# A change to a kernel

A Trainium2 kernel in raw Bass. Each change is traced through the code before it is run; then its result is given, and at the end why.

## The inputs

The reference program's inputs, by name, type and shape:

~~~text
x: float32 [4096, 128]
adj: float32 [4096, 4096]
L0_gnn_W: float32 [128, 128]
L0_gnn_B: float32 [128]
L1_gnn_gat_W: float32 [3, 128, 128]
L1_gnn_gat_a: float32 [3, 256, 1]
L1_gnn_edge_Wih: float32 [384, 128]
L1_gnn_edge_Whh: float32 [384, 128]
L1_gnn_edge_bih: float32 [384]
L1_gnn_edge_bhh: float32 [384]
L1_gnn_node_Wih: float32 [384, 128]
L1_gnn_node_Whh: float32 [384, 128]
L1_gnn_node_bih: float32 [384]
L1_gnn_node_bhh: float32 [384]
~~~

## The kernel

This version passes the check below. Parts that the changes do not touch are left out, as marked.

~~~python
from contextlib import ExitStack
import concourse.bass as bass
from concourse import mybir
F32 = mybir.dt.float32
BF16 = mybir.dt.bfloat16
FP8 = mybir.dt.float8e4
U32 = mybir.dt.uint32
I32 = mybir.dt.int32
U8 = mybir.dt.uint8
ALU = mybir.AluOpType
ACT = mybir.ActivationFunctionType
AX = mybir.AxisListType.X
P = 128
# ... lines 14 to 17 left out
CAND = 8 * SEG
SLOTS = 16
CHUNKS = 5
# ... lines 21 to 23 left out
RKEY, RROW, RSLOT, RVAL = 0, 1, 2, 3
REC = 4
RECS = REC * CHUNKS + 1
HEADS = 3
ROW = P + 3
HALF = P // 2
HALF_EDGES = EDGES // 2
WINDOWS = 6
EPS = 1e-5
BIG = 9e15
FP8_ONE = 56
class Chain:
    def __init__(self, eng, sem):
        self.eng, self.sem, self.n = eng, sem, 0
# ... lines 38 to 40 left out
    def mark(self, ins):
        self.n += 1
        ins.then_inc(self.sem, 1)
    def wait(self):
        self.eng.wait_ge(self.sem, self.n)
    def link(self, ins):
        self.mark(ins)
        self.wait()
# ... lines 49 to 74 left out
def spread(ap, axis, shape):
    return ap.unsqueeze(axis).broadcast_to(shape)
# ... lines 77 to 83 left out
        def sb(name, shape, dt, ctx=root):
            return ctx.enter_context(nc.sbuf_tensor(name, shape, dt))
        def ps(name, shape, dt, ctx=root):
            return ctx.enter_context(nc.psum_tensor(name, shape, dt))
        def sem(name, ctx):
            return root.enter_context(nc.semaphore(name))
# ... lines 90 to 99 left out
        m["before"] = sb("before", [P, P], F32)
        m["own"] = sb("own", [P, 1], F32)
        m["first"] = sb("first", [P, 1], F32)
# ... lines 103 to 176 left out
        dve.tensor_scalar(m["first"][:, :], m["own"][:, :], float(HALF), float(HALF_EDGES), ALU.is_ge, ALU.mult)\
# ... lines 178 to 181 left out
def extract(nc, ctx, sb, ps, sem, m, x_d, adj_d):
# ... lines 183 to 185 left out
    S = sb("S", [P, 2, CHUNKS + 1, P], F32, ctx)
# ... lines 187 to 221 left out
    s_dist = sem("s_dist", ctx)
# ... lines 223 to 257 left out
    def _(pool):
# ... lines 259 to 266 left out
        def step(t, b, h):
            if not early(t, 2):
# ... lines 269 to 273 left out
                for c in range(CHUNKS):
                    at = RROW * CHUNKS + c
# ... lines 276 to 298 left out
    def _(dve):
        ch = Chain(dve, s_v)
        def step(t, b, h):
# ... lines 302 to 308 left out
            shape = [P, CHUNKS, CAND]
# ... lines 310 to 336 left out
            if scanned or packed:
                ch.wait()
# ... lines 339 to 341 left out
            if scanned:
# ... lines 343 to 345 left out
                ch.wait()
                dve.sem_inc(s_cnt, 1)
            if packed:
                ch.wait()
# ... lines 350 to 356 left out
            ch.wait()
# ... lines 358 to 364 left out
            if packed:
                ch.wait()
# ... lines 367 to 371 left out
                ch.mark(dve.tensor_scalar(pay[:, b, BASE:BASE + 1], psB[:, 0:1], m["first"][:, :], None, ALU.add))
# ... lines 373 to 375 left out
            ch.wait()
# ... lines 377 to 382 left out
            if packed:
                ch.wait()
# ... lines 385 to 388 left out
            ch.wait()
# ... lines 390 to 394 left out
            if scanned:
                dve.wait_ge(s_dist, t + 1)
                dve.sem_inc(s_gv, 1)
                dve.tensor_scalar(Q[:, :], Q[:, :], half[:, :], None, ALU.is_lt)
                ch.wait()
# ... lines 400 to 417 left out
    def _(act):
# ... lines 419 to 431 left out
        def keep(t, g):
# ... lines 433 to 436 left out
            act.activation(m["maskT"][:, 8 * g:8 * g + 8, bass.ds(t * P, P)],
                           psT[:, g % 2, :].rearrange("p (j i) -> p j i", i=P), ACT.Copy,
                           scale=float(FP8_ONE)).then_inc(s_mask, 1)
        def expo(t, b):
            act.wait_ge(s_q, t + 1)
            act.sem_inc(s_ga, 1)
            act.activation(e[:, b, :], q[:, b, :], ACT.Exp, scale=-2.0).then_inc(s_exp, 1)
        def keep_sum(t, b):
# ... lines 445 to 447 left out
            act.activation(m["yT"][:, t, :], psY[:, b, 0:P], ACT.Copy).then_inc(s_y, 1)
        def step(t, b, h):
# ... lines 450 to 457 left out
            if not over(t, NT):
                act.wait_ge(s_mid, t + 1)
                act.sem_inc(s_ga, 1)
                act.activation(Q[:, :], m["iota"][:, :], ACT.Abs, bias=middle[:, :]).then_inc(s_dist, 1)
# ... lines 462 to 464 left out
    def _(pe):
        def turn(t, b, h):
# ... lines 467 to 511 left out
def first_norm(nc, root, ctx, sb, ps, sem, m, d, table_d, padded_d):
    FOUR = 4
# ... lines 514 to 523 left out
    w["H"] = sb("H", [P, NT, P], F32, root)
    w["mv"] = sb("mv_all", [P, NT, 2], F32, root)
    w["rstd"] = sb("rstd", [P, NT], F32, root)
    m["power"] = sb("power", [P, FOUR], F32, root)
    s_var, s_sd, s_pow = sem("s_var", ctx), sem("s_sd", ctx), sem("s_pow", ctx)
# ... lines 529 to 539 left out
    H = w["H"]
# ... lines 541 to 543 left out
    st = sb("st", [P, FOUR, 6], F32, ctx)
    mv = sb("mv", [P, FOUR, 2], F32, ctx)
# ... lines 546 to 569 left out
    s_ch = sem("s_ch2", ctx)
# ... lines 571 to 589 left out
    def _(sp):
        sp.dma_start(w["W0"][:, :], d["L0_gnn_W"]).then_inc(s_w0, 16)
        sp.dma_start(B0[:, :], d["L0_gnn_B"].partition_broadcast(P)).then_inc(s_w0, 16)
        def load(g, b, h):
# ... lines 594 to 596 left out
            sp.dma_start(H[:, bass.ds(g * FOUR, FOUR), :], rows_of(d["x"], g)).then_inc(s_x[b], 16)
        all_groups(sp, load)
        def store(g, b, h):
            sp.wait_ge(s_h, g + 1)
            sp.sem_inc(s_gs, 1)
            sp.dma_start(rows_of(table_d, g), H[:, bass.ds(g * FOUR, FOUR), :]).then_inc(s_tab[b], 16)
# ... lines 603 to 608 left out
    def _(pool):
# ... lines 610 to 614 left out
        pool.memset(m["power"][:, :], -0.5).then_inc(s_pow, 1)
        pool.wait_ge(s_pow, 1)
        def power(g, b, h):
            pool.wait_ge(s_var, g + 1)
            pool.sem_inc(s_gp, 1)
            four = w["rstd"][:, bass.ds(g * FOUR, FOUR)]
            pool.tensor_tensor(four, four, m["power"][:, :], ALU.pow).then_inc(s_sd, 1)
# ... lines 622 to 628 left out
    def _(act):
        def fetch(g, b, h):
# ... lines 631 to 633 left out
            act.activation(yb[:, b, :, :], m["yT"][:, bass.ds(g * FOUR, FOUR), :], ACT.Copy).then_inc(s_yb, 1)
        all_groups(act, fetch)
        def copy(g, b, h):
            act.wait_ge(s_ht, g + 1)
            act.sem_inc(s_ga, 1)
            act.activation(hT[:, bass.ds(g * FOUR, FOUR), :], psM[:, b, :, :], ACT.Copy).then_inc(s_htc, 1)
        all_groups(act, copy)
    @block.tensor
    def _(pe):
# ... lines 643 to 666 left out
        def turn(g, b):
# ... lines 668 to 671 left out
            for j in range(FOUR):
                last = pe.transpose(psM[:, b, j, :], H[:, g * FOUR + j, :], m["ident"][:, :])
# ... lines 674 to 680 left out
        def step(g, b, h):
            turn(g, b)
# ... lines 683 to 689 left out
    def _(dve):
        ch = Chain(dve, s_ch)
# ... lines 692 to 696 left out
        def biased(g, b, h):
            dve.wait_ge(s_x[b], 16 * (h + 1))
            dve.sem_inc(s_gv, 1)
            for j in range(FOUR):
                row = H[:, g * FOUR + j, :]
# ... lines 702 to 704 left out
        def rows(g, b, h, last_one=False):
# ... lines 706 to 709 left out
            four = H[:, bass.ds(g * FOUR, FOUR), :]
# ... lines 711 to 713 left out
            ch.wait()
            dve.sem_inc(s_pre, 1)
            for j in range(FOUR):
                last = dve.bn_stats(st[:, j, :], w["H"][:, g * FOUR + j, :])
            ch.link(last)
            for j in range(FOUR):
                last = dve.bn_aggr(mv[:, j, :], st[:, j, :])
            ch.link(last)
            dve.tensor_copy(w["mv"][:, bass.ds(g * FOUR, FOUR), :], mv[:, :, :])
            dve.tensor_scalar(w["rstd"][:, bass.ds(g * FOUR, FOUR)], mv[:, :, 1], EPS, None, ALU.add)\
                .then_inc(s_var, 1)
# ... lines 725 to 730 left out
        bias = Chain(dve, s_bc)
        dve.wait_ge(s_bl, 16 * len(bias_loads))
        dve.tensor_tensor(bsum[:, :], bi[:, :], bh[:, :], ALU.add)
        bias.link(dve.tensor_tensor(bi[:, :], bi[:, :], bh[:, :], ALU.add))
        for j in range(3):
            bias.link(dve.tensor_copy(parts[:, j, :], bi[:, :]))
            if j < 2:
                bias.link(dve.tensor_tensor(bi[:, :], bi[:, :], parts[:, j, :], ALU.subtract))
# ... lines 739 to 743 left out
        def normalise(g, b, h):
            for j in range(FOUR):
                t = g * FOUR + j
                last = dve.tensor_scalar(w["H"][:, t, :], w["H"][:, t, :], w["mv"][:, t, 0:1],
# ... lines 748 to 750 left out
        for i, (_, key, j) in enumerate(names):
# ... lines 752 to 756 left out
        bias.link(dve.tensor_scalar(w["bias8"][:, :, :], columns, 0.5, None, ALU.mult))
        dve.tensor_copy(w["bias8"][:, :, 2:3], columns[:, :, 2:3])
    return w
def edge_tables(sb, ctx):
    e = {}
    e["idx"] = sb("idx_all", [P, NT, CHUNKS], U32, ctx)
    e["row"] = sb("row_all", [P, NT, WINDOWS], F32, ctx)
# ... lines 764 to 768 left out
def logits(nc, ctx, sb, ps, sem, m, w, e, table_d):
    M9 = 3 * HEADS
    W = 512
    GROUPS, WIDE = 4, 32
# ... lines 773 to 798 left out
    def _(dve):
        ch = Chain(dve, s_c3)
# ... lines 801 to 808 left out
        def record(at):
            return m["rec_all"][:, :, at * CHUNKS:(at + 1) * CHUNKS]
# ... lines 811 to 813 left out
        dve.tensor_scalar(e["row"][:, :, 3:6], record(RROW)[:, :, 2:5], -float(HALF), None, ALU.add)
        dve.tensor_tensor(e["slot"][:, :, :, :], spread(spread(m["iota"][:, 1:SLOTS + 1], 1, [P, CHUNKS, SLOTS]),
                                                        1, [P, NT, CHUNKS, SLOTS]),
                          spread(record(RSLOT), 3, [P, NT, CHUNKS, SLOTS]), ALU.is_equal)
        ch.wait()
        dve.scalar_tensor_tensor(e["idx"][:, :, :], none[:, :, :], -1.0, record(RKEY), ALU.add, ALU.add)
        dve.scalar_tensor_tensor(e["mid"][:, :], e["half"][:, :], 0.5, m["ends"][:, :], ALU.add, ALU.subtract)
        ch.link(dve.tensor_tensor(e["nb"][:, :, :], spread(m["halves"][:, :], 1, [P, NT, SLOTS]),
                                  spread(e["half"][:, :], 2, [P, NT, SLOTS]), ALU.is_lt))
# ... lines 823 to 829 left out
    def _(pe):
# ... lines 831 to 838 left out
        for r in range(ROUNDS):
            for j in range(NT):
                for q in range(GROUPS):
                    at = (r * GROUPS + q) * W
                    last = pe.matmul(psU[q * WIDE:(q + 1) * WIDE, r, :], parts[:, j, :],
                                     m["maskT"][:, j, at:at + W].bitcast(FP8),
# ... lines 845 to 850 left out
    def _(act):
        for r in range(ROUNDS):
            act.wait_ge(s_u, r + 1)
            act.activation(U[:, r, :], psU[:, r, :], ACT.Copy).then_inc(s_uc, 1)
# ... lines 855 to 863 left out
def carve(region):
    at = [0]
    def place(*shape, dt=F32):
        n = 4
        for x in shape:
            n *= x
        ap = region[:, at[0]:at[0] + n].bitcast(dt)
        at[0] += n
        assert at[0] <= region.shape[1]
        if len(shape) == 2:
            return ap.rearrange("p (a b) -> p a b", b=shape[1])
        if len(shape) == 3:
            return ap.rearrange("p (a b c) -> p a b c", b=shape[1], c=shape[2])
        if len(shape) == 4:
            return ap.rearrange("p (a b c e) -> p a b c e", b=shape[1], c=shape[2], e=shape[3])
        return ap
    return place
class Gru:
    def __init__(self, tag, ctx, place, ps, sem, m, w, hb, supT, s_h, s_supc):
        self.m, self.w, self.hb, self.supT = m, w, hb, supT
        self.s_h, self.s_supc = s_h, s_supc
# ... lines 885 to 893 left out
        self.st = place(6)
        self.mv = place(bufs, 2)
# ... lines 896 to 902 left out
        self.s_nsc = sem("s_nsc" + tag, ctx)
# ... lines 904 to 908 left out
        self.s_var = sem("s_var3" + tag, ctx)
        self.s_root = sem("s_root" + tag, ctx)
        self.s_out = sem("s_rows" + tag, ctx)
    def turn_h(self, pe, t, b, landed):
        pe.wait_ge(self.s_h[b], landed)
        if not (isinstance(t, int) and t < 1):
            pe.wait_ge(self.s_nsc, t)
        pe.sem_inc(self.s_gt, 1)
        pe.transpose(self.psH, self.hb[:, b, :], self.m["ident"][:, :]).then_inc(self.s_ht, 1)
    def copy_h(self, act, t, b):
        act.wait_ge(self.s_ht, t + 1)
        act.sem_inc(self.s_ga, 1)
        act.activation(self.hT[:, b, :], self.psH, ACT.Copy).then_inc(self.s_htc, 1)
    def support(self, pe, t, b):
        pe.wait_ge(self.s_supc, t + 1)
        pe.wait_ge(self.s_htc, t + 1)
        pe.sem_inc(self.s_gt, 1)
        for k in range(HEADS):
            last = pe.matmul(self.psN, self.w["gatW"][:, k, :], self.supT[:, b, k + 1, :],
                             start=(k == 0), stop=(k == HEADS - 1))
        last.then_inc(self.s_ns, 1)
    def copy_support(self, act, t, b):
        act.wait_ge(self.s_ns, t + 1)
        act.sem_inc(self.s_ga, 1)
        act.activation(self.nsT[:, b, :], self.psN, ACT.Copy, scale=1.0 / HEADS).then_inc(self.s_nsc, 1)
# ... lines 934 to 944 left out
    def from_supports(self, pe, t, b):
        pe.wait_ge(self.s_nsc, t + 1)
# ... lines 947 to 951 left out
    def tanh_rz(self, act, t, b):
        act.wait_ge(self.s_gru, t + 1)
        act.sem_inc(self.s_ga, 1)
        act.activation(self.g1[:, b, :, :], self.psG[:, b, :, 0:2 * P], ACT.Tanh, scale=0.5).then_inc(self.s_g1, 1)
# ... lines 956 to 959 left out
    def n_input(self, dve, ch, t, b, part):
# ... lines 961 to 966 left out
        elif part == 1:
            ch.wait()
            dve.scalar_tensor_tensor(nn[:, :, :], nn[:, :, :], 0.5, psG[:, :, 2 * P:3 * P],
                                     ALU.mult, ALU.add).then_inc(self.s_nn, 1)
    def blend(self, dve, ch, t, b, landed, part):
        m, w, hb = self.m, self.w, self.hb
        g1, nt, df, oo, st, mv = self.g1[:, b], self.nt[:, b], self.df, self.oo, self.st, self.mv[:, b, :]
        if part == 0:
# ... lines 975 to 977 left out
            ch.mark(dve.tensor_tensor(df[:, :, :], spread(hb[:, b, :], 1, [P, 2, P]), nt[:, :, :], ALU.subtract))
            return
        ch.wait()
        if part == 1:
            ch.mark(dve.scalar_tensor_tensor(df[:, :, :], g1[:, :, P:2 * P], 1.0, df[:, :, :], ALU.add, ALU.mult))
        elif part == 2:
            ch.mark(dve.scalar_tensor_tensor(df[:, :, :], df[:, :, :], 0.5, nt[:, :, :], ALU.mult, ALU.add))
        elif part == 3:
            ch.mark(dve.tensor_tensor(oo[:, :], df[:, 0, :], df[:, 1, :], ALU.add))
        elif part == 4:
            ch.mark(dve.scalar_tensor_tensor(w["H"][:, t, :], oo[:, :], m["rec_all"][:, t, RECS - 1:RECS],
                                             hb[:, b, :], ALU.mult, ALU.add))
        elif part == 5:
            dve.sem_inc(self.s_res, 1)
            ch.mark(dve.bn_stats(st[:, :], w["H"][:, t, :]))
        elif part == 6:
            ch.mark(dve.bn_aggr(mv, st[:, :]))
        elif part == 7:
            dve.tensor_scalar(self.root[:, b, :], mv[:, 1:2], EPS, None, ALU.add).then_inc(self.s_var, 1)
    def power(self, pool, t, b):
        pool.wait_ge(self.s_var, t + 1)
        pool.sem_inc(self.s_gp, 1)
        pool.tensor_tensor(self.root[:, b, :], self.root[:, b, :], self.m["power"][:, 0:1], ALU.pow)\
            .then_inc(self.s_root, 1)
    def normalise(self, dve, t, b):
        dve.wait_ge(self.s_root, t + 1)
        dve.sem_inc(self.s_gv, 1)
        dve.tensor_scalar(self.w["H"][:, t, :], self.w["H"][:, t, :], self.mv[:, b, 0:1], self.root[:, b, :],
                          ALU.subtract, ALU.mult).then_inc(self.s_out, 1)
def attention(nc, ctx, sb, ps, sem, m, w, e, padded_d, out):
    place = carve(m["maskT"][:, :, :].rearrange("p a b -> p (a b)"))
    K4 = HEADS + 1
    C = CHUNKS
    GB = 8
# ... lines 1012 to 1023 stand in the diff
    Q = [place(EDGES // 2).bitcast(BF16) for _ in range(3)]
    EO = place(2, C, HEADS * SLOTS)
    L = place(2, HEADS, SLOTS)
# ... lines 1027 to 1033 left out
    pe3 = place(2, C * HEADS)
    vr = place(2, C * HEADS)
    coef = place(2, C * HEADS)
    supT = place(3, K4, WIDE)
# ... lines 1038 to 1041 left out
    nn = place(2, WIDE)
    nt = place(2, WIDE)
    df = place(2, WIDE)
    both = place(WIDE)
# ... lines 1046 to 1054 stand in the diff
    psM = ps("psM3", [P, 512], F32, ctx)
    psN = ps("psN3", [P, WIDE], F32, ctx)
    psR = ps("psR3", [P, WIDE], F32, ctx)
    psZ = ps("psZ3", [P, WIDE], F32, ctx)
    psI = ps("psI3", [P, WIDE], F32, ctx)
# ... lines 1060 to 1068 stand in the diff
     s_o, s_tr, s_fin, s_var, s_root, s_shift, s_rows) = (sem(n + "4", ctx) for n in names)
    block = ctx.enter_context(nc.Block())
    def value(t, c):
        return m["rec_all"][:, t, RVAL * C + c:RVAL * C + c + 1]
    def chunk_of(v):
        return v if v < SIDE else v - 1
    def landed(t):
        return 16 * C * (t // GB + 1)
    def nth(k, j):
        return 2 * k + j + 1
    def h_of(k):
        a, n = batches[k]
        return hT[:, a:a + n, :].rearrange("p t i -> p (t i)")
    def width(k):
        return batches[k][1] * P
    @block.sync
    def _(sp):
        for k, (a, n) in enumerate(batches):
            sp.wait_ge(s_rows, k + 1)
            sp.dma_start(out[a * P:(a + n) * P, :].rearrange("(t p) c -> p t c", p=P),
                         H[:, a:a + n, :]).then_inc(s_stored, 16)
# ... lines 1090 to 1096 stand in the diff
                pool.wait_ge(s_le, t - GB + 1)
            for c in range(C):
                pool.indirect_dma_start(G[:, t % GB, c, :], None, padded_d[:, :],
                                        bass.IndirectOffsetOnAxis(ap=e["idx"][:, t, c:c + 1], axis=0))\
                    .then_inc(s_gath[t % GB], 16)
# ... lines 1102 to 1113 stand in the diff
        ch = Chain(dve, s_ch)
        by_head = [P, HEADS, SLOTS]
        def one_hot(t):
# ... lines 1117 to 1122 stand in the diff
            dve.wait_ge(s_gath[t % GB], landed(t))
            if t >= 2:
                dve.wait_ge(s_l, t - 1)
            shape = [P, C, HEADS, SLOTS]
            dve.tensor_tensor(EO[:, t % 2, :, :].rearrange("p c (k s) -> p c k s", s=SLOTS),
                              spread(e["slot"][:, t, :, :], 2, shape),
                              spread(G[:, t % GB, :, P:ROW], 3, shape), ALU.mult).then_inc(s_eo, 1)
        def near_edges(t):
            dve.wait_ge(s_dist, t + 1)
            dve.tensor_scalar(Q[t % 3][:, :], Q[t % 3][:, :], e["half"][:, t:t + 1], None, ALU.is_lt)\
                .then_inc(s_near, 1)
        def softmax(t, part):
            b = t % 2
            if part == 0:
                dve.wait_ge(s_l, t + 1)
                ch.mark(dve.tensor_tensor(L[:, b, :, :],
                                          psL[:, 0:HEADS * SLOTS].rearrange("p (k s) -> p k s", s=SLOTS),
                                          spread(e["nb"][:, t, :], 1, by_head), ALU.add))
            elif part == 1:
                ch.wait()
                ch.mark(dve.tensor_reduce(mrd[:, b, 0:HEADS], L[:, b, :, :], AX, ALU.max))
            elif part == 2:
                ch.wait()
                dve.tensor_tensor(L[:, b, :, :], L[:, b, :, :], spread(mrd[:, b, 0:HEADS], 2, by_head),
                                  ALU.subtract).then_inc(s_lgt, 1)
            elif part == 3:
                dve.wait_ge(s_p, t + 1)
                ch.mark(dve.tensor_reduce(den[:, b, :], E[:, b, :, :], AX, ALU.add))
            elif part == 4:
                ch.wait()
                ch.mark(dve.reciprocal(mrd[:, b, HEADS:2 * HEADS], den[:, b, :]))
        def split(t, part):
            b = t % 2
            ch.wait()
# ... lines 1157 to 1160 left out
            elif part == 1:
                ch.mark(dve.tensor_tensor(rest[:, b, :], mrd[:, b, :], parts[b][:, 0, :], ALU.subtract))
            elif part == 2:
                ch.mark(dve.tensor_copy(parts[b][:, 1, :], rest[:, b, :]))
            elif part == 3:
                dve.tensor_tensor(parts[b][:, 2, :], rest[:, b, :], parts[b][:, 1, :], ALU.subtract)\
                    .then_inc(s_pn, 1)
        def edges_of(x, b):
            return x[:, b, :].rearrange("p (c k) -> p c k", k=HEADS)
        def coefficients(t, part):
# ... lines 1171 to 1176 left out
            elif part == 1:
                dve.wait_ge(s_mr, t + 1)
                dve.tensor_tensor(edges_of(le, b), G[:, t % GB, :, P:ROW], me[:, :, 0:HEADS], ALU.subtract)\
                    .then_inc(s_le, 1)
            elif part == 2:
                ch.mark(dve.tensor_tensor(edges_of(vr, b), me[:, :, HEADS:2 * HEADS],
                                          spread(m["rec_all"][:, t, RVAL * C:(RVAL + 1) * C], 2, [P, C, HEADS]),
# ... lines 1184 to 1202 stand in the diff
            if part == 0:
                dve.wait_ge(s_gr, nth(k, j))
                dve.wait_ge(s_hnb, nth(k, j))
                if k:
                    dve.wait_ge(s_nt, nth(k - 1, j))
                dve.scalar_tensor_tensor(nn[:, j, 0:n], gr[:, j, 0:n], 1.0, hn[:, j, 0:n], ALU.add, ALU.mult)\
                    .then_inc(s_na, 1)
            else:
                dve.wait_ge(s_na, nth(k, j))
                dve.wait_ge(s_in, nth(k, j))
                dve.tensor_tensor(nn[:, j, 0:n], nn[:, j, 0:n], psI[:, 0:n], ALU.add).then_inc(s_nn, 1)
        def blend(k, j, part):
            n = width(k)
            if part == 0:
                dve.wait_ge(s_nt, nth(k, j))
                ch.mark(dve.tensor_tensor(df[:, j, 0:n], h_of(k), nt[:, j, 0:n], ALU.subtract))
            else:
                dve.wait_ge(s_gz, nth(k, j))
                ch.wait()
                dve.scalar_tensor_tensor(df[:, j, 0:n], gz[:, j, 0:n], 1.0, df[:, j, 0:n], ALU.add, ALU.mult)\
                    .then_inc(s_ee, 1)
        def collect(k, part):
# ... lines 1225 to 1227 left out
            elif part == 1:
                dve.wait_ge(s_ee, nth(k, 1))
                ch.mark(dve.tensor_tensor(both[:, 0:n], df[:, 0, 0:n], df[:, 1, 0:n], ALU.add))
            else:
                if k:
                    dve.wait_ge(s_tr, k)
                ch.wait()
                dve.scalar_tensor_tensor(oT[:, 0:n], both[:, 0:n], 0.5, total[:, 0:n], ALU.mult, ALU.add)\
                    .then_inc(s_o, 1)
        def rows_of(k, i, part):
            a, n = batches[k]
            h = H[:, a + i, :]
# ... lines 1240 to 1242 left out
                                                ALU.mult, ALU.add)
                ch.mark(last)
            elif part == 1:
                ch.wait()
# ... lines 1247 to 1289 stand in the diff
                    yield
                    collect(k, 0)
                    yield
                    collect(k, 1)
# ... lines 1294 to 1305 stand in the diff
            if now:
                softmax(t, 0)
            next(work, None)
            if now:
# ... lines 1310 to 1343 left out
        for t in range(LAST + 1):
            step(t)
    @block.scalar
    def _(act):
        def distances(t):
            if t >= 3:
                act.wait_ge(s_me, t - 2)
            act.activation(Q[t % 3][:, :], m["iota"][:, :], ACT.Abs, bias=e["mid"][:, t:t + 1]).then_inc(s_dist, 1)
        def node_sum(t):
            act.wait_ge(s_hot, t + 1)
            if t >= 2:
                act.wait_ge(s_sup, t - 1)
            for v in range(WINDOWS):
# ... lines 1357 to 1368 stand in the diff
            return w["bias8"][:, j, g:g + 1]
        def keep_support(k):
# ... lines 1371 to 1377 stand in the diff
            act.wait_ge(s_r, nth(k, j))
            if k:
                act.wait_ge(s_na, nth(k - 1, j))
            act.activation(gr[:, j, 0:n], psR[:, 0:n], ACT.Tanh, bias=bias(j, 0), scale=0.5).then_inc(s_gr, 1)
        def from_state(k, j):
            n = width(k)
            act.wait_ge(s_hn, nth(k, j))
            if k:
                act.wait_ge(s_na, nth(k - 1, j))
            act.activation(hn[:, j, 0:n], psH[:, 0:n], ACT.Identity, bias=bias(j, 3), scale=0.5).then_inc(s_hnb, 1)
        def update_gate(k, j):
            n = width(k)
            act.wait_ge(s_z, nth(k, j))
            if k:
                act.wait_ge(s_ee, nth(k - 1, j))
            act.activation(gz[:, j, 0:n], psZ[:, 0:n], ACT.Tanh, bias=bias(j, 1), scale=0.5).then_inc(s_gz, 1)
        def new_state(k, j):
            n = width(k)
            act.wait_ge(s_nn, nth(k, j))
            if k:
                act.wait_ge(s_o, k)
            act.activation(nt[:, j, 0:n], nn[:, j, 0:n], ACT.Tanh, bias=bias(j, 2)).then_inc(s_nt, 1)
        def normalise(k):
# ... lines 1401 to 1408 stand in the diff
                act.wait_ge(s_lgt, t + 1)
                act.activation(E[:, t % 2, :, :], L[:, t % 2, :, :], ACT.Exp).then_inc(s_p, 1)
            if 2 <= t < NT + 2:
                keep_sums(t - 2)
            if 1 <= t <= NT:
                b = (t - 1) % 2
# ... lines 1415 to 1441 stand in the diff
        def row_logits(t):
            pe.wait_ge(s_eo, t + 1)
            pe.wait_ge(s_hot, t + 1)
            if t >= 1:
                pe.wait_ge(s_lgt, t)
            for v in range(WINDOWS):
                side = v // SIDE
                last = pe.matmul(psL[side * HALF:(side + 1) * HALF, 0:HEADS * SLOTS], R[:, t % 4, v, :],
                                 EO[:, t % 2, chunk_of(v), :], start=(v % SIDE == 0), stop=(v % SIDE == SIDE - 1))
            last.then_inc(s_l, 1)
# ... lines 1452 to 1457 stand in the diff
            for v in range(WINDOWS):
                side = v // SIDE
                last = pe.matmul(psS[:, side * wide:(side + 1) * wide], G[:, t % GB, chunk_of(v), 0:P],
                                 S[:, t % 2, v, :], start=(v % SIDE == 0), stop=(v % SIDE == SIDE - 1))
            last.then_inc(s_sup, 1)
        def to_edges(t):
            pe.wait_ge(s_pn, t + 1)
            pe.wait_ge(s_near, t + 1)
# ... lines 1466 to 1472 left out
        def gate(psum, k, j, g, of_h, of_x, done):
            n = width(k)
            x = nsT[:, 0:n] if j else supT[:, k % 3, 0, 0:n]
            if of_h:
                last = pe.matmul(psum[:, 0:n], w["hh"][:, j, g * P:(g + 1) * P], h_of(k), start=True, stop=not of_x)
# ... lines 1478 to 1488 stand in the diff
            last.then_inc(s_ns, 1)
        def reset_gate(k, j):
            if nth(k, j) > 1:
                pe.wait_ge(s_gr, nth(k, j) - 1)
            if j:
                pe.wait_ge(s_nsc, k + 1)
            gate(psR, k, j, 0, True, True, s_r)
        def update_gate(k, j):
            if nth(k, j) > 1:
                pe.wait_ge(s_gz, nth(k, j) - 1)
            gate(psZ, k, j, 1, True, True, s_z)
        def from_state(k, j):
            if nth(k, j) > 1:
                pe.wait_ge(s_hnb, nth(k, j) - 1)
            gate(psH, k, j, 2, True, False, s_hn)
        def from_input(k, j):
            if nth(k, j) > 1:
                pe.wait_ge(s_nn, nth(k, j) - 1)
# ... lines 1507 to 1516 stand in the diff
        def step(t):
            if t < NT:
                row_logits(t)
            if 1 <= t <= NT:
# ... lines 1521 to 1542 stand in the diff
    step(0)
    with eng.Fori(1, NT) as t:
        step(t)
class DenseSum:
# ... lines 1547 to 1552 left out
    def turn(self, pe, src, n, multiply):
        for c in range(NT // 4):
            for j in range(4):
                at = (4 * c + j) * P
                last = pe.transpose(self.psT[:, j, :], src[:, at:at + P], self.m["ident"][:, :])
# ... lines 1558 to 1563 left out
    def copy(self, act, n):
        for c in range(NT // 4):
            act.wait_ge(self.s_turned, n * (NT // 4) + c + 1)
            act.sem_inc(self.s_ga, 1)
            act.activation(self.T[:, :, :], self.psT[:, :, :], ACT.Copy).then_inc(self.s_copied, 1)
def weights_dense(nc, ctx, sb, ps, sem, m, x_d, adj_d):
    place = carve(m["maskT"][:, :, :].rearrange("p a b -> p (a b)"))
    A, B, X = place(N), place(N), place(NT, P)
    s_x, s_a, s_q, s_e, s_wt, s_sum, s_y, s_ch = (
# ... lines 1573 to 1589 left out
    def _(dve):
        ch = Chain(dve, s_ch)
# ... lines 1592 to 1607 left out
    def _(act):
        def step(t):
            act.wait_ge(s_q, t + 1)
            act.sem_inc(s_ga, 1)
            act.activation(B[:, :], B[:, :], ACT.Exp, scale=-2.0).then_inc(s_e, 1)
# ... lines 1613 to 1615 left out
            act.activation(m["yT"][:, t, :], psY[:, 0:P], ACT.Copy).then_inc(s_y, 1)
        tile_by_tile(act, step)
    @block.tensor
    def _(pe):
        pe.wait_ge(s_x, 16)
        def step(t):
# ... lines 1622 to 1625 left out
            ds.turn(pe, A, t, lambda j, block_t, first, last: pe.matmul(
                psY[:, 0:P], X[:, j, :], block_t, start=first, stop=last)).then_inc(s_sum, 1)
        tile_by_tile(pe, step)
def logits_dense(nc, ctx, sb, ps, sem, m, w, adj_d, logit_d):
    place = carve(m["maskT"][:, :, :].rearrange("p a b -> p (a b)"))
# ... lines 1631 to 1634 left out
    s_a, s_m, s_u, s_e6, s_t, s_tc, s_out, s_ch = (
# ... lines 1636 to 1653 left out
    def _(dve):
        ch = Chain(dve, s_ch)
# ... lines 1656 to 1671 left out
    def _(act):
        def step(t):
# ... lines 1674 to 1677 left out
            act.activation(rows[0:K2, bass.ds(t * P, P)], psR[0:K2, 0:P], ACT.Copy).then_inc(s_tc, 1)
        tile_by_tile(act, step)
    @block.tensor
    def _(pe):
        def step(t):
            pe.wait_ge(s_m, t + 1)
            pe.sem_inc(s_gt, 1)
            for n, mask in ((0, Mp), (1, Mm)):
                last = ds.turn(pe, mask, 2 * t + n, lambda j, block_t, first, last, n=n: pe.matmul(
                    psU[:, n, 0:K2], block_t, w["V"][:, j, :], start=first, stop=last))
# ... lines 1688 to 1694 left out
def attention_dense(nc, ctx, sb, ps, sem, m, w, adj_d, table_d, logit_d, out):
    place = carve(m["maskT"][:, :, :].rearrange("p a b -> p (a b)"))
    K4 = HEADS + 1
# ... lines 1698 to 1700 left out
    place = carve(m["yT"][:, :, :].rearrange("p a b -> p (a b)").bitcast(U8))
    hb = place(1, P)
    supT = place(1, K4, P)
    mx, den = place(1), place(1)
    psS = ps("psS_d", [P, K4, P], F32, ctx)
    s_all, s_h0, s_a, s_el, s_m, s_lk, s_lg, s_ex, s_s, s_sum, s_supc, s_stored, s_ch = (
        sem(n + "_ad", ctx) for n in ("all", "h0", "a", "el", "m", "lk", "lg", "ex", "s", "sum", "supc", "st", "ch"))
    s_gv, s_gp, s_ga, s_gt, s_gs = m["gates"]
    ds = DenseSum("ad", ctx, place, ps, sem, m, s_ga, s_gt)
    gru = Gru("d", ctx, place, ps, sem, m, w, hb, supT, [s_h0], s_supc)
    block = ctx.enter_context(nc.Block())
    @block.sync
    def _(sp):
# ... lines 1714 to 1728 left out
        sp.dma_start(out.rearrange("(t p) c -> p t c", p=P), w["H"][:, :, :]).then_inc(s_stored, 16)
        sp.wait_ge(s_stored, 16)
    @block.gpsimd
    def _(pool):
        tile_by_tile(pool, lambda t: gru.power(pool, t, 0))
    @block.vector
    def _(dve):
        ch = Chain(dve, s_ch)
        def step(t):
# ... lines 1738 to 1745 left out
            for k in range(HEADS):
                if k:
                    dve.wait_ge(s_sum, K4 * t + k + 1)
# ... lines 1749 to 1769 left out
    def _(act):
        def step(t):
            gru.copy_h(act, t, 0)
            ds.copy(act, K4 * t)
            for k in range(HEADS):
# ... lines 1775 to 1777 left out
                ds.copy(act, K4 * t + k + 1)
            act.wait_ge(s_sum, K4 * (t + 1))
            act.sem_inc(s_ga, 1)
            act.activation(supT[:, 0, :, :], psS[:, :, :], ACT.Copy).then_inc(s_supc, 1)
# ... lines 1782 to 1786 left out
    def _(pe):
        pe.wait_ge(s_all, 16)
        def step(t):
            gru.turn_h(pe, t, 0, 16 * (t + 1))
            for k in range(K4):
# ... lines 1792 to 1796 left out
                ds.turn(pe, L if k else A, K4 * t + k, lambda j, block_t, first, last, k=k: pe.matmul(
                    psS[:, k, :], hall[:, j, :], block_t, start=first, stop=last)).then_inc(s_sum, 1)
            gru.support(pe, t, 0)
# ... lines 1800 to 1805 left out
def kernel(**inputs):
# ... lines 1807 to 1811 left out
    for name in NAMES:
        a = _np.ascontiguousarray(inputs[name])
        arrays[f"in_{name}"] = a
        tensors[name] = nc.dram_tensor(f"in_{name}", a.shape, mybir.dt.from_np(a.dtype), kind="ExternalInput").ap()
# ... lines 1816 to 1819 left out
~~~

## The check

Each version is built for the chip and then run in the instruction-level simulator with its race detector on. The run must end, and the outputs must be finite and agree with the reference within bounds. A version can fail by a data race, a semaphore race, a deadlock, NaN or inf, wrong values, a read of memory that it has not written, or a refusal by the build. The simulator fills memory that was never written with NaN and refuses most reads of bytes that still belong to an earlier tile.

## Change 1, to the kernel above

~~~diff
--- before.py
+++ after.py
@@ -1012,12 +1012,21 @@
     SIDE = WINDOWS // 2
     BATCH = 4
     WIDE = BATCH * P
-    batches = [(4 * k, 4) for k in range(7)] + [(28, 2), (30, 2)]
-    begin = [4 * k + 6 for k in range(9)]
-    LAST = begin[-1] + 10
+    batches = [(4 * k, 4) for k in range(6)] + [(24, 2), (26, 2), (28, 2), (30, 1), (31, 1)]
+    begin = [4 * k + 5 for k in range(6)] + [28, 30, 32, 33, 34]
     batch_of = {a + i: k for k, (a, n) in enumerate(batches) for i in range(n)}
-    def stages(t, *offsets):
-        return [(k, o) for o in offsets for k in range(len(batches)) if begin[k] + o == t]
+    SPREAD = dict(sums=0, reset0=1, reset1=2, update1=3, turn=6, act0=0, act1=1, act2=2, act3=3, act4=4,
+                  new0=2, blend0=3, new1=4, blend1=5, rows0=6, rows2=7, power=12, shift=14)
+    PAIR = dict(sums=0, reset0=0, reset1=1, update1=1, turn=4, act0=0, act1=0, act2=1, act3=1, act4=2,
+                new0=1, blend0=2, new1=2, blend1=3, rows0=4, rows2=4, power=5, shift=6)
+    SHORT = dict(sums=0, reset0=0, reset1=0, update1=0, turn=2, act0=0, act1=0, act2=0, act3=0, act4=1,
+                 new0=0, blend0=1, new1=1, blend1=1, rows0=2, rows2=2, power=3, shift=3)
+    rhythm = [SPREAD] * 6 + [PAIR] * 2 + [SHORT] * 3
+    LAST = max(begin[k] + rhythm[k]["shift"] for k in range(len(batches)))
+    def stages(t, *names):
+        return [(k, name) for k in range(len(batches)) for name in names if begin[k] + rhythm[k][name] == t]
+    uses = sorted((begin[k] + rhythm[k][name], k, name) for k in range(len(batches)) for name in ("sums", "turn"))
+    psN_free = {(k, name): uses[i - 1][1:] for i, (_, k, name) in enumerate(uses) if i}
     G = place(GB, C, ROW)
     R = place(4, WINDOWS, HALF)
     S = place(2, WINDOWS, K4 * HALF)
@@ -1046,9 +1055,9 @@
     total = place(WIDE)
     oT = place(WIDE)
     st = place(BATCH, 6)
-    mv = place(2, 2 * BATCH).rearrange("p b (t y) -> p b t y", y=2)
-    rt = place(2, BATCH)
-    shift = place(2, BATCH)
+    mv = place(4, 2 * BATCH).rearrange("p b (t y) -> p b t y", y=2)
+    rt = place(4, BATCH)
+    shift = place(4, BATCH)
     H, hT = w["H"], m["yT"]
     psS = ps("psS", [P, 2 * K4 * HALF], F32, ctx)
     psL = ps("psL3", [P, 512], F32, ctx)
@@ -1060,9 +1069,9 @@
     psH = ps("psH3", [P, WIDE], F32, ctx)
     s_gath = [sem(f"s_gath3{q}", ctx) for q in range(GB)]
     names = ("s_hot", "s_eo", "s_l", "s_lgt", "s_p", "s_pn", "s_me", "s_mr", "s_le", "s_pe", "s_cf", "s_s0", "s_sup",
-             "s_supc", "s_dist", "s_near", "s_stored", "s_ch4")
+             "s_supc", "s_dist", "s_near", "s_stored", "s_ch4", "s_s3", "s_cc")
     (s_hot, s_eo, s_l, s_lgt, s_p, s_pn, s_me, s_mr, s_le, s_pe, s_cf, s_s0, s_sup,
-     s_supc, s_dist, s_near, s_stored, s_ch) = (sem(n + "3", ctx) for n in names)
+     s_supc, s_dist, s_near, s_stored, s_ch, s_s3, s_cc) = (sem(n + "3", ctx) for n in names)
     names = ("s_ns", "s_nsc", "s_r", "s_z", "s_in", "s_hn", "s_gr", "s_gz", "s_hnb", "s_na", "s_nn", "s_nt", "s_ee",
              "s_o", "s_tr", "s_fin", "s_var", "s_root", "s_shift", "s_rows")
     (s_ns, s_nsc, s_r, s_z, s_in, s_hn, s_gr, s_gz, s_hnb, s_na, s_nn, s_nt, s_ee,
@@ -1090,7 +1099,6 @@
         sp.wait_ge(s_stored, 16 * len(batches))
     @block.gpsimd
     def _(pool):
-        AHEAD = 6
         def gather(t):
             if t >= GB:
                 pool.wait_ge(s_sup, t - GB + 1)
@@ -1102,12 +1110,12 @@
         def power(k):
             n = batches[k][1]
             pool.wait_ge(s_var, k + 1)
-            pool.tensor_tensor(rt[:, k % 2, 0:n], rt[:, k % 2, 0:n], m["power"][:, 0:n], ALU.pow)\
+            pool.tensor_tensor(rt[:, k % 4, 0:n], rt[:, k % 4, 0:n], m["power"][:, 0:n], ALU.pow)\
                 .then_inc(s_root, 1)
-        for t in range(LAST + AHEAD):
+        for t in range(LAST + 1):
             if t < NT:
                 gather(t)
-            for k, _ in stages(t - AHEAD, 8):
+            for k, _ in stages(t, "power"):
                 power(k)
     @block.vector
     def _(dve):
@@ -1117,6 +1125,7 @@
             if t >= 4:
                 dve.wait_ge(s_l, t - 3)
                 dve.wait_ge(s_s0, t - 3)
+                dve.wait_ge(s_s3, t - 3)
             dve.tensor_tensor(R[:, t % 4, :, :], spread(m["iota"][:, 0:HALF], 1, [P, WINDOWS, HALF]),
                               spread(e["row"][:, t, :], 2, [P, WINDOWS, HALF]), ALU.is_equal).then_inc(s_hot, 1)
         def edge_logits(t):
@@ -1184,19 +1193,22 @@
                                           ALU.mult))
             elif part == 3:
                 dve.wait_ge(s_pe, t + 1)
+                if t >= 2:
+                    dve.wait_ge(s_s3, t - 1)
                 ch.wait()
-                ch.mark(dve.tensor_tensor(coef[:, b, :], pe3[:, b, :], vr[:, b, :], ALU.mult))
+                dve.tensor_tensor(coef[:, b, :], pe3[:, b, :], vr[:, b, :], ALU.mult).then_inc(s_cc, 1)
             elif part == 4:
                 if t >= 2:
                     dve.wait_ge(s_sup, t - 1)
-                ch.wait()
-                shape = [P, SIDE, HEADS, HALF]
+                dve.wait_ge(s_cc, t + 1)
+                shape = [P, SIDE, HEADS - 1, HALF]
                 for side in range(2):
                     first = side * SIDE
                     last = dve.tensor_tensor(
-                        S[:, b, first:first + SIDE, HALF:K4 * HALF].rearrange("p v (k i) -> p v k i", i=HALF),
+                        S[:, b, first:first + SIDE, HALF:HEADS * HALF].rearrange("p v (k i) -> p v k i", i=HALF),
                         spread(R[:, t % 4, first:first + SIDE, :], 2, shape),
-                        spread(edges_of(coef, b)[:, chunk_of(first):chunk_of(first) + SIDE, :], 3, shape), ALU.mult)
+                        spread(edges_of(coef, b)[:, chunk_of(first):chunk_of(first) + SIDE, 0:HEADS - 1], 3, shape),
+                        ALU.mult)
                 last.then_inc(s_cf, 1)
         def candidate(k, j, part):
             n = width(k)
@@ -1247,43 +1259,43 @@
                 ch.mark(dve.bn_stats(st[:, i, :], h))
             else:
                 ch.wait()
-                ch.mark(dve.bn_aggr(mv[:, k % 2, i, :], st[:, i, :]))
+                ch.mark(dve.bn_aggr(mv[:, k % 4, i, :], st[:, i, :]))
         def pair(k, first):
             a, n = batches[k]
             here = range(first, min(first + 2, n))
             for part in range(3):
                 for i in here:
                     rows_of(k, i, part)
-            if first + 2 >= n and here:
+            if first + 2 >= n:
                 ch.wait()
-                dve.tensor_scalar(rt[:, k % 2, 0:n], mv[:, k % 2, 0:n, 1], EPS, None, ALU.add).then_inc(s_var, 1)
+                if k >= 4:
+                    dve.wait_ge(s_rows, k - 3)
+                dve.tensor_scalar(rt[:, k % 4, 0:n], mv[:, k % 4, 0:n, 1], EPS, None, ALU.add).then_inc(s_var, 1)
         def shifts(k):
             n = batches[k][1]
             dve.wait_ge(s_root, k + 1)
-            if k >= 2:
-                dve.wait_ge(s_rows, k - 1)
-            dve.scalar_tensor_tensor(shift[:, k % 2, 0:n], mv[:, k % 2, 0:n, 0], -1.0, rt[:, k % 2, 0:n],
+            if k >= 4:
+                dve.wait_ge(s_rows, k - 3)
+            dve.scalar_tensor_tensor(shift[:, k % 4, 0:n], mv[:, k % 4, 0:n, 0], -1.0, rt[:, k % 4, 0:n],
                                      ALU.mult, ALU.mult).then_inc(s_shift, 1)
         def gru(t):
-            for k, o in stages(t, 10, 2, 3, 4, 5, 6, 7):
-                if o == 10:
-                    shifts(k)
-                elif o == 2:
+            for k, stage in stages(t, "new0", "new1", "blend0", "blend1", "rows0", "rows2", "shift"):
+                if stage == "new0":
                     candidate(k, 0, 0)
                     yield
                     candidate(k, 0, 1)
                     yield
-                elif o == 3:
+                elif stage == "new1":
                     candidate(k, 1, 0)
                     yield
-                elif o == 4:
                     candidate(k, 1, 1)
                     yield
+                elif stage == "blend0":
                     blend(k, 0, 0)
                     yield
                     blend(k, 0, 1)
                     yield
-                elif o == 5:
+                elif stage == "blend1":
                     blend(k, 1, 0)
                     yield
                     blend(k, 1, 1)
@@ -1294,12 +1306,15 @@
                     yield
                     collect(k, 2)
                     yield
-                elif o == 6:
+                elif stage == "rows0":
                     pair(k, 0)
                     yield
-                elif o == 7:
-                    pair(k, 2)
-                    yield
+                elif stage == "rows2":
+                    if batches[k][1] > 2:
+                        pair(k, 2)
+                        yield
+                else:
+                    shifts(k)
         def step(t):
             now, after, second = t < NT, t < NT - 1, 1 <= t <= NT
             work = gru(t)
@@ -1357,12 +1372,21 @@
                 last = act.activation(S[:, t % 2, v, 0:HALF], R[:, t % 4, v, :], ACT.Copy,
                                       scale=value(t, chunk_of(v)))
             last.then_inc(s_s0, 1)
+        def last_head(t):
+            act.wait_ge(s_cc, t + 1)
+            if t >= 2:
+                act.wait_ge(s_sup, t - 1)
+            for v in range(WINDOWS):
+                at = chunk_of(v) * HEADS + HEADS - 1
+                last = act.activation(S[:, t % 2, v, HEADS * HALF:K4 * HALF], R[:, t % 4, v, :], ACT.Copy,
+                                      scale=coef[:, t % 2, at:at + 1])
+            last.then_inc(s_s3, 1)
         def keep_sums(t):
             k = batch_of[t]
             at = (t - batches[k][0]) * P
             act.wait_ge(s_sup, t + 1)
             if k >= 3:
-                act.wait_ge(s_z, nth(k - 3, 1))
+                act.wait_ge(s_in, nth(k - 3, 1))
             act.activation(supT[:, k % 3, :, at:at + P].rearrange("p k (s i) -> p s k i", i=HALF),
                            psS[:, :].rearrange("p (s k i) -> p s k i", k=K4, i=HALF), ACT.Copy).then_inc(s_supc, 1)
         def bias(j, g):
@@ -1371,7 +1395,7 @@
             n = width(k)
             act.wait_ge(s_ns, k + 1)
             if k:
-                act.wait_ge(s_z, nth(k - 1, 1))
+                act.wait_ge(s_in, nth(k - 1, 1))
             act.activation(nsT[:, 0:n], psN[:, 0:n], ACT.Copy, scale=1.0 / HEADS).then_inc(s_nsc, 1)
         def reset_gate(k, j):
             n = width(k)
@@ -1401,8 +1425,8 @@
             a, n = batches[k]
             act.wait_ge(s_shift, k + 1)
             for i in range(n):
-                last = act.activation(H[:, a + i, :], H[:, a + i, :], ACT.Identity, bias=shift[:, k % 2, i:i + 1],
-                                      scale=rt[:, k % 2, i:i + 1])
+                last = act.activation(H[:, a + i, :], H[:, a + i, :], ACT.Identity, bias=shift[:, k % 4, i:i + 1],
+                                      scale=rt[:, k % 4, i:i + 1])
             last.then_inc(s_rows, 1)
         def step(t):
             if t < NT:
@@ -1415,27 +1439,28 @@
                 act.wait_ge(s_le, t)
                 act.activation(pe3[:, b, :], le[:, b, :], ACT.Exp).then_inc(s_pe, 1)
                 node_sum(t - 1)
+                last_head(t - 1)
             if t < NT - 1:
                 distances(t + 1)
-            for k, o in stages(t, 11, 0, 1, 2, 3, 4):
-                if o == 11:
+            for k, stage in stages(t, "act0", "act1", "act2", "act3", "act4", "shift"):
+                if stage == "act0":
+                    from_state(k, 0)
+                    keep_support(k)
+                elif stage == "act1":
+                    reset_gate(k, 0)
+                elif stage == "act2":
+                    update_gate(k, 0)
+                    reset_gate(k, 1)
+                elif stage == "act3":
+                    new_state(k, 0)
+                    from_state(k, 1)
+                    update_gate(k, 1)
+                elif stage == "act4":
+                    new_state(k, 1)
+                else:
                     normalise(k)
-                elif o == 0:
-                    keep_support(k)
-                    reset_gate(k, 0)
-                elif o == 1:
-                    from_state(k, 0)
-                    update_gate(k, 0)
-                elif o == 2:
-                    reset_gate(k, 1)
-                    from_state(k, 1)
-                    new_state(k, 0)
-                elif o == 3:
-                    update_gate(k, 1)
-                elif o == 4:
-                    new_state(k, 1)
         distances(0)
-        for t in range(LAST + 2):
+        for t in range(LAST + 1):
             step(t)
     @block.tensor
     def _(pe):
@@ -1452,6 +1477,7 @@
         def weighted_sums(t):
             pe.wait_ge(s_cf, t + 1)
             pe.wait_ge(s_s0, t + 1)
+            pe.wait_ge(s_s3, t + 1)
             if t >= 1:
                 pe.wait_ge(s_supc, t)
             wide = K4 * HALF
@@ -1478,11 +1504,14 @@
             if of_x:
                 last = pe.matmul(psum[:, 0:n], w["ih"][:, j, g * P:(g + 1) * P], x, start=not of_h, stop=True)
             last.then_inc(done, 1)
+        def psN_is_read(k, name):
+            if (k, name) in psN_free:
+                of, what = psN_free[k, name]
+                pe.wait_ge(s_nsc if what == "sums" else s_var, of + 1)
         def support(k):
             n = width(k)
             pe.wait_ge(s_supc, batches[k][0] + batches[k][1])
-            if k >= 2:
-                pe.wait_ge(s_var, k - 1)
+            psN_is_read(k, "sums")
             for i in range(HEADS):
                 last = pe.matmul(psN[:, 0:n], w["gatW"][:, i, :], supT[:, k % 3, i + 1, 0:n],
                                  start=(i == 0), stop=(i == HEADS - 1))
@@ -1507,10 +1536,7 @@
             gate(psI, k, j, 2, False, True, s_in)
         def turn_rows(k):
             pe.wait_ge(s_o, k + 1)
-            if k + 1 < len(batches):
-                pe.wait_ge(s_nsc, k + 2)
-            else:
-                pe.wait_ge(s_var, k)
+            psN_is_read(k, "turn")
             for i in range(batches[k][1]):
                 last = pe.transpose(psN[:, i * P:(i + 1) * P], oT[:, i * P:(i + 1) * P], m["ident"][:, :])
             last.then_inc(s_tr, 1)
@@ -1521,22 +1547,22 @@
                 to_edges(t - 1)
             if 2 <= t < NT + 2:
                 weighted_sums(t - 2)
-            for k, o in stages(t, 6, 0, 1, 2, 3):
-                if o == 6:
+            for k, stage in stages(t, "sums", "reset0", "reset1", "update1", "turn"):
+                if stage == "sums":
+                    from_state(k, 0)
+                    support(k)
+                elif stage == "reset0":
+                    reset_gate(k, 0)
+                    from_input(k, 0)
+                elif stage == "reset1":
+                    update_gate(k, 0)
+                    reset_gate(k, 1)
+                elif stage == "update1":
+                    from_state(k, 1)
+                    update_gate(k, 1)
+                    from_input(k, 1)
+                else:
                     turn_rows(k)
-                elif o == 0:
-                    support(k)
-                    reset_gate(k, 0)
-                elif o == 1:
-                    from_state(k, 0)
-                    from_input(k, 0)
-                    update_gate(k, 0)
-                elif o == 2:
-                    reset_gate(k, 1)
-                    from_state(k, 1)
-                else:
-                    from_input(k, 1)
-                    update_gate(k, 1)
         for t in range(LAST + 1):
             step(t)
 def tile_by_tile(eng, step):
~~~

### Trace

1. The hunks in order.
   - Schedule: `batches` becomes 11 (six of 4, three of 2, two of 1), with `begin`, three rhythms, `LAST`, `stages` by name, and a `psN_free` table.
   - `mv`, `rt`, `shift` go from 2 to 4 slots; `s_s3` and `s_cc` are added.
   - Pool: `power` uses `k % 4`, stage "power", and the loop length changes.
   - Vector: `one_hot` waits `s_s3`; `coefficients` part 3 increments `s_cc`; part 4 writes two heads; `pair`, `shifts` and `gru` are rewritten.
   - Scalar: `last_head` is new; `keep_sums` and `keep_support` wait `s_in` instead of `s_z`; the stage order changes.
   - PE: `weighted_sums` waits `s_s3`; `psN_is_read` is new; gate order changes.

2. Coverage and stage ticks. 6·4=24, then 24-25, 26-27, 28-29, 30, 31: 32 tiles. `begin` is 5,9,13,17,21,25,28,30,32,33,34. Shift ticks are 19,23,27,31,35,39 for SPREAD, 34,36 for PAIR, and 35,36,37 for SHORT. So `LAST` = 39, set by k=5, whose shift comes after that of k=6 to 10. Semaphores are counted by k, so order across batches matters wherever stages of a later batch precede those of an earlier one.

3. Power ticks are 17,21,25,29,33,37 for k=0..5, 33,35 for k=6,7, and 35,36,37 for k=8,9,10. k=5 is at begin 25+12 = 37, while k=6 is at 28+5 = 33. Pool order is therefore: tick 33 k=4, k=6; tick 35 k=7, k=8; tick 36 k=9; tick 37 k=5, k=10. `power(6)` executes `pool.wait_ge(s_var, k + 1)` with 7, before `power(5)`. `s_root` then counts power completions, not k.

4. Vector order of the `s_var` increments. rows2 ticks: SPREAD begin+7 = 12,16,20,24,28,32; PAIR begin+4 = 32,34; SHORT begin+2 = 34,35,36. Only rows0 exists for n ≤ 2: k=6 at 32, k=7 at 34, k=8 at 34, k=9 at 35, k=10 at 36. `stages` iterates k outermost, so at tick 32 k=5 rows2 comes before k=6 rows0. `s_var` order is 0..10, and the counts are by k. Rows themselves are in order.

5. Do the shifts match `s_root`? Vector at tick 34 runs `shifts(6)`, which executes `dve.wait_ge(s_root, k + 1)` with 7. Pool by then has powers 0,1,2,3,4,6 (ticks 17 to 33), six increments. The seventh comes from `power(7)` at Pool tick 35, which waits `s_var` ≥ 8. That eighth increment is from `pair(7, 0)`, rows0 of k=7, Vector tick 34. Within tick 34 `stages` gives (6,"shift") first, then (7,"rows0"), since k is outermost. So Vector blocks on `s_root` ≥ 7 before it can run `pair(7,0)`, and Pool blocks at `power(7)` on `s_var` ≥ 8. Is `s_root` raised anywhere else? The only printed increment in this block is in `power`. That would be a cycle, provided Pool's stage order is as computed.

6. Recheck of the numbers. `rhythm = [SPREAD] * 6 + [PAIR] * 2 + [SHORT] * 3`: k=5 is SPREAD, and k=6 is PAIR. `begin = [4 * k + 5 for k in range(6)] + [28, 30, 32, 33, 34]`: k=5 is 25, k=6 is 28. SPREAD power is 12, giving 37; PAIR power is 5, giving 33; PAIR shift is 6, giving 34. The Pool loop `for t in range(LAST + 1)` calls `for k, _ in stages(t, "power")` in tick order: tick 33 gives k=4 (21+12) and k=6, tick 34 none, tick 35 k=7 (30+5) and k=8 (32+3). The one Pool stream is sequential, so `power(5)` at tick 37 cannot move ahead. The cycle stands unless an earlier wait stops the engines first.

7. Other order-by-count effects earlier than tick 34. At Vector tick 31 `shifts(3)` needs `s_root` ≥ 4 from `power(3)` at tick 29, satisfied. The guard `if k >= 4: dve.wait_ge(s_rows, k - 3)` in `pair`: `pair(4,2)` at tick 28 needs `s_rows` ≥ 1, from `normalise(0)` at Scalar tick 19. `pair(5,2)` at tick 32 needs 2 (tick 23), and `pair(6,0)` at 32 needs 3 (tick 27). All come from earlier ticks.

8. psN order up to the same point. sums ticks equal `begin`; turn ticks are 11,15,19,23,27,31 for SPREAD, 32,34 for PAIR, and 34,35,36 for SHORT. Each use waits on the reader of the previous one in `uses`. `turn_rows(5)` at 31 waits on sums 7 at 30, read by `keep_support(7)` at Scalar tick 30. At tick 32 the `uses` sort gives (32,6,"turn") then (32,8,"sums"), and PE runs k=6 before k=8, which agrees. `support(8)` waits `s_var` ≥ 7, from `pair(6,0)` at Vector tick 32; that pair needs `s_tr` for k=6, issued by PE just before. This closes.

9. Gates before tick 34. PE `from_state(0,0)` precedes `support(0)`; `gate(psH, ...)` with `of_x` False needs only `hT`. SPREAD `new0` at begin+2 needs `s_gr` and `s_hnb` of (k,0), Scalar begin+1 and begin+0. `candidate(k,0,1)` needs `s_in` from `from_input(k,0)` at PE begin+1. `new1` at begin+4 needs `reset_gate(k,1)`, Scalar act2 at begin+2, and `from_state(k,1)` at act3. `update_gate(k,1)` on Scalar precedes blend1. `new_state(k,0)` at act3 follows `new0` at begin+2, and Vector's blend0 at begin+3 waits for it. No backward dependency appears here.

10. Replaced supT guard. `from_input(k,1)` is the last gate on PE at update1 and uses x = `nsT` when j=1; `supT` slot 0 serves j=0. In-order PE completion makes `s_in` ≥ `nth(k,1)` cover the earlier gates, as the Trainium skill states that matmuls start and complete in program order. The move from `s_z` to `s_in` is right, since `update_gate(k, 1)` now precedes `from_input(k, 1)`.

11. The split heads. Part 4 writes columns HALF to HEADS·HALF = 64 to 192; `last_head` writes 192 to 256; `node_sum` writes 0 to 64. The ranges are disjoint and fill K4·HALF. `last_head(t)` follows `s_cc` ≥ t+1, and PE waits `s_cf`, `s_s0`, `s_s3`. The `coef` reuse is guarded by `dve.wait_ge(s_s3, t - 1)`. R slot reuse waits `s_s3` ≥ t-3, tile t-4's completion. Scale `coef[:, ..., at:at+1]` is a [P,1] float32 pointer, legal. Scalar at tick t waits `s_le` and `s_cc` for tile t-1, work that Vector performs during tick t as `second`; the exact Vector order lies in lines left out.

12. Slot growth is small: `mv` adds 64 bytes, `rt` and `shift` 32 each per partition.

13. Can `s_root` reach 7 by any other route? `power(7)` is the only next Pool increment, blocked on `s_var` ≥ 8; `s_var` has seven increments (k=0..6) when Vector stops at `shifts(6)`. `gru` is a generator whose stages run in sequence, so `pair(7,0)` cannot pass the blocked wait. Vector, then Pool, then Scalar and the store on `s_rows` wait for ever.

14. Even with more increments, counting would be wrong: `power(6)` raises `s_root` to 6, the value `shifts(5)` takes as its own, while `power(5)` runs later. `shifts(5)` at Vector tick 39 comes after that stuck wait, so the hang is met first. The riskier-looking `last_head` and psN accesses closed on their waits. The forecast is a deadlock, Vector holding at `s_root` ≥ 7 and Pool at `s_var` ≥ 8.

Verdict before the run: it deadlocks (chance of passing: 4 in 100).

### Result

The version deadlocked.

~~~text
DeadlockException: Deadlock detected!
simulate(): machine quiescent with 10 timeline(s) still parked — deadlock:
  Core 0: DVE waits for ACT, ACT waits for DVE.
  The program has branches, so an instruction said to be still to come may never run.
  Core 0: DVE is stuck at I-6149 (TensorTensor, kernel.py:1230): s_nt4 (Sem208) is 0 and must be >= 1. ACT I-7909 (Activation, kernel.py:1423) would add 1, but comes 18 instructions after I-7885, where ACT is stuck; 21 more instructions would add to it.
  Core 0: ACT is stuck at I-7885 (Activation, kernel.py:1434): s_lgt3 (Sem231) is 8 and must be >= 9. DVE I-6156 (TensorTensor, kernel.py:1155) would add 1, but comes 4 instructions after I-6149, where DVE is stuck; 23 more instructions would add to it.
  Core 0: SP is stuck at I-5262 (DMACopy, kernel.py:1097): s_rows4 (Sem200) is 0 and must be >= 1. ACT I-8253 (Activation, kernel.py:1428) would add 1, but comes 271 instructions after I-7885, where ACT is stuck; 10 more instructions would add to it.
  Core 0: PE is stuck at I-9058 (EventSemaphore, just before kernel.py:1474): s_eo3 (Sem229) is 9 and must be >= 10. DVE I-6163 (TensorTensor, kernel.py:1136) would add 1, but comes 8 instructions 
~~~

## Trying a fix

DVE holds in `blend(0, 0, 0)` on `s_nt` ≥ 1; ACT holds on `s_lgt` ≥ 9, eighteen instructions before the increment. Both are at tick 8: SPREAD has `blend0=3` beside `act3=3`, and DVE's ninth `s_lgt` follows the blend. The PE line is cut. `blend0=4` puts the blend after ACT's tick. The tail has the same slip. PE's `from_input(6, 0)` at 28 needs DVE's `new1` of batch 5 at 29, behind `softmax(29, 0)`. SHORT at 32 meets `last_head`, and `collect(8, 2)` precedes `turn_rows(7)`. Begins 29, 31, 34, 35, 36 separate these. Step 5's power cycle remains real: batch 5 needs its rows at 31, power at 34 and shift at 35, so that counts follow k. Changing only schedule numbers keeps every guard.

~~~diff
--- before.py
+++ after.py
@@ -1014,13 +1014,13 @@
     WIDE = BATCH * P
     batches = [(4 * k, 4) for k in range(6)] + [(24, 2), (26, 2), (28, 2), (30, 1), (31, 1)]
-    begin = [4 * k + 5 for k in range(6)] + [28, 30, 32, 33, 34]
+    begin = [4 * k + 5 for k in range(6)] + [29, 31, 34, 35, 36]
     batch_of = {a + i: k for k, (a, n) in enumerate(batches) for i in range(n)}
     SPREAD = dict(sums=0, reset0=1, reset1=2, update1=3, turn=6, act0=0, act1=1, act2=2, act3=3, act4=4,
-                  new0=2, blend0=3, new1=4, blend1=5, rows0=6, rows2=7, power=12, shift=14)
+                  new0=2, blend0=4, new1=4, blend1=5, rows0=6, rows2=7, power=12, shift=14)
     PAIR = dict(sums=0, reset0=0, reset1=1, update1=1, turn=4, act0=0, act1=0, act2=1, act3=1, act4=2,
                 new0=1, blend0=2, new1=2, blend1=3, rows0=4, rows2=4, power=5, shift=6)
     SHORT = dict(sums=0, reset0=0, reset1=0, update1=0, turn=2, act0=0, act1=0, act2=0, act3=0, act4=1,
                  new0=0, blend0=1, new1=1, blend1=1, rows0=2, rows2=2, power=3, shift=3)
-    rhythm = [SPREAD] * 6 + [PAIR] * 2 + [SHORT] * 3
+    rhythm = [SPREAD] * 5 + [dict(SPREAD, rows2=6, power=9, shift=10)] + [PAIR] * 2 + [SHORT] * 3
     LAST = max(begin[k] + rhythm[k]["shift"] for k in range(len(batches)))
     def stages(t, *names):
~~~

Blends now follow the tick of their tanh. Power ticks end 33, 34, 34, 36, 37, 38, 39 and shift ticks 35, 35, 35, 37, 37, 38, 39, both in order of k; `LAST` stays 39. `keep_sums(31)` at 33 needs `s_in` of batch 7, issued at 32. The risks are the left-out part of the Vector step, which likely drains `work`, since tick 31 holds six yields, and a race or space fault that the hang hid. The counts close on paper. Chance of passing: 77 in 100.

The patched version passed the check.

The run confirms the new schedule as a whole; no edit was tested alone, and no chip ran it. The patch cures the cycle, giving up a tick for SPREAD's `blend0` and one or two for batches 6 to 10. By the printed waits act2 could have taken `new_state(k, 0)` for the pair at tick 8 instead. SHORT still has `act4=1, blend1=1`, so not all "Blends now follow". "Batch 5 needs its rows at 31" serves `support(7)`, not count order. "SHORT at 32 meets `last_head`" guesses at left-out lines. "Begins 29, 31, 34, 35, 36 separate these" is too strong: `from_input(6, 0)` and `new1` of batch 5 now share tick 29, and `collect(8, 2)` and `turn_rows(7)` share tick 35. That suffices, since PE issues `row_logits(29)`, which `softmax(29, 0)` needs, before `from_input(6, 0)`, and `turn_rows(7)` comes first among the stages of PE's tick 35.

## Why change 1 failed

The rule that decides the case shows in the message, which places each missing increment behind the other engine's stuck instruction: an engine's stream is in order, so a wait holds everything behind it. Before the change `new_state(k, 0)` ran on Scalar at offset 2 and its blend on Vector at offset 4, so this tanh had two ticks' lead. By the code a chip would hang too, since both semaphore waits can never be met.

The trace in hindsight. The outcome was reached by a wrong cause; steps 5 and 6 decided it.
Step 9: "No backward dependency appears here" is false for at least two pairs: SPREAD's blend0 with act3, and PE's `from_input(6, 0)` with `new1` of batch 5. Steps 8 and 9 also missed `collect(8, 2)` at Vector tick 33, whose wait for `s_tr` ≥ 8 needs `turn_rows(7)` at PE tick 34.
Step 13's "when Vector stops at `shifts(6)`" and step 14's "Vector holding at `s_root` ≥ 7" are false: Vector held at tick 8, long before tick 34.
The `s_root` cycle recounts correctly, but the run never reached it. The patched version lacks it: the powers of k=4 to 7 come at 33, 34, 34, 36 and the shifts at 35, 35, 35, 37.
Step 11 left Vector's order within a tick to left-out lines; the first result did not settle the accesses after tick 8, and the patched version's run reported no fault in them.

To carry over. When stages of a software pipeline move between ticks, check each producer and consumer that land on the same tick: list the waits that precede the producer within its step, and see whether the consumer's engine satisfies them before or after its own wait. Do the same where a consumer's tick comes before its producer's.
